# A change to a kernel

A Trainium2 kernel in raw Bass. Each change is traced through the code before it is run; then its result is given, and at the end why.

## The inputs

From the reference program:

~~~python
kernel_name = 'mk_metaformer_d1_conv_nchw256_r4_f57372'
_drawn_inputs = setup_inputs
def setup_inputs(seed: int=0):
    np.random.seed(seed)
    _w = jnp.asarray
    def _rec_inputs():
        import jax
        import jax.numpy as jnp
        _gk = jax.random.key(seed)
        x = -7.109e-05 + 0.9999 * jax.random.normal(jax.random.fold_in(_gk, 1), (16, 64, 32, 32), jnp.float32)
        return x
    x = _rec_inputs()
    def _L0_conv_setup():
        import jax, jax.numpy as jnp
        import numpy as np
        B, C, H, W_ = (16, 64, 32, 32)
        key = jax.random.key(seed)
        k1, k2 = jax.random.split(key)
        x = jax.random.normal(k1, (B, C, H, W_), dtype=jnp.float32)
        Wm = jax.random.normal(k2, (C, C), dtype=jnp.float32) * (1.0 / np.sqrt(C))
        b = jnp.zeros((C,), dtype=jnp.float32)
        return {'x': x, 'W': Wm, 'b': b}
    _L0_conv_all = _L0_conv_setup()
    _L0_conv_in = {k: v for k, v in _L0_conv_all.items() if k in ('W', 'b')}
    del _L0_conv_all
    def _L0_ffn_setup():
        import math
        import jax, jax.numpy as jnp
        import numpy as np
        CAPACITY_FACTOR = 1.25
        key = jax.random.key(seed)
        ks = jax.random.split(key, 5)
        B, L, D, F, E = (8, 2048, 64, 256, 8)
        h = jax.random.normal(ks[0], (B, L, D), dtype=jnp.float32)
        gate_w = jax.random.normal(ks[1], (D, E), dtype=jnp.float32) * 0.02
        gate_b = jnp.zeros((E,), dtype=jnp.float32)
        w1 = jax.random.normal(ks[2], (E, D, F), dtype=jnp.float32) * (1.0 / math.sqrt(D))
        b1 = jnp.zeros((E, F), dtype=jnp.float32)
        w2 = jax.random.normal(ks[3], (E, F, D), dtype=jnp.float32) * (1.0 / math.sqrt(F))
        b2 = jnp.zeros((E, D), dtype=jnp.float32)
        return {'h': h, 'gate_w': gate_w, 'gate_b': gate_b, 'w1': w1, 'b1': b1, 'w2': w2, 'b2': b2}
    _L0_ffn_all = _L0_ffn_setup()
    _L0_ffn_in = {k: v for k, v in _L0_ffn_all.items() if k in ('gate_w', 'gate_b', 'w1', 'b1', 'w2', 'b2')}
    del _L0_ffn_all
    return {'x': x, 'L0_conv_W': _L0_conv_in['W'], 'L0_conv_b': _L0_conv_in['b'], 'L0_ffn_gate_w': _L0_ffn_in['gate_w'], 'L0_ffn_gate_b': _L0_ffn_in['gate_b'], 'L0_ffn_w1': _L0_ffn_in['w1'], 'L0_ffn_b1': _L0_ffn_in['b1'], 'L0_ffn_w2': _L0_ffn_in['w2'], 'L0_ffn_b2': _L0_ffn_in['b2']}
def setup_inputs(seed=0):
    import zlib
    import numpy as np
    out = dict(_drawn_inputs(seed))
    spreads = {'L0_conv_b': (0.0, 0.529),
     'L0_ffn_gate_b': (0.0, 0.1),
     'L0_ffn_b1': (0.0, 0.8),
     'L0_ffn_b2': (0.0, 0.8)}
    factors = {}
    for name, (base, spread) in spreads.items():
        noise = np.random.default_rng([zlib.crc32(name.encode()), seed]).standard_normal(out[name].shape)
        drawn = base * np.exp(spread * noise) if base else spread * noise
        out[name] = jnp.asarray(drawn.astype(out[name].dtype))
    for name, factor in factors.items():
        out[name] = (out[name] * factor).astype(out[name].dtype)
    return out
~~~

## The kernel

This version passes the check below. Parts that the changes do not touch are left out, as marked.

~~~python
import concourse.bass as bass
from concourse import mybir
from contextlib import ExitStack
NB, C, HW = 16, 64, 1024
P = 128
NG = NB // 2
TT = HW // P
S = 2 * TT
E, F = 8, 256
NTOK = NB * HW
CAP = -(-NTOK * 5 // (4 * E))
SLOTS = E * CAP
ROW = C + 2
ST = CAP // P
UT = 4
NU = ST // UT
YG = 4
SIDE = 32
SURE = 1
class Group:
    def __init__(self, loop, offset):
        self.g = 2 * loop + offset
        self.u = offset % 2
        self.half = loop + offset // 2
class Turn:
    def __init__(self, loop, offset, front=True, back=True, ahead=True):
        self.i = 2 * loop + offset
        self.front = Group(loop, offset) if front else None
        self.back = Group(loop, offset - 1) if back else None
        self.ahead = Group(loop, offset + 1) if ahead else None
def unit_at(k, local):
    k, local = k + local // (2 * NU), local % (2 * NU)
    return k, local, 2 * NU * k + local, 2 * k + local // NU, local // NU, local % NU, local % 2
def build(nc, x, conv_w, conv_b, gate_w, gate_b, w1, b1, w2, b2, const, dft, out):
    fp32, bf16, u32, i32 = mybir.dt.float32, mybir.dt.bfloat16, mybir.dt.uint32, mybir.dt.int32
    ALU, ACT, AX = mybir.AluOpType, mybir.ActivationFunctionType, mybir.AxisListType
    slot_rows = nc.dram_tensor("slot_rows", (SLOTS, ROW), fp32, kind="Internal").ap()
    token_out = nc.dram_tensor("token_out", (NTOK, C), fp32, kind="Internal").ap()
    x_rows = x.rearrange("b c h w -> (b c) (h w)")
    out_rows = out.rearrange("b c h w -> (b c) (h w)")
    with ExitStack() as ctx:
        def sb(name, shape, dt=fp32):
            return ctx.enter_context(nc.sbuf_tensor(name, shape, dt))
        def ps(name, shape):
            return ctx.enter_context(nc.psum_tensor(name, shape, fp32))
        def sem(name):
            return ctx.enter_context(nc.semaphore(name))
        kc = sb("kc", [P, const.shape[1]])
# ... lines 49 to 53 left out
        ident, centre, before, ones, dft_rows, own_q, scan_keep, e_less_8, token_of = views
# ... lines 55 to 64 left out
        w1_in = [sb(f"w1_in{i}", [P, F]) for i in range(2)]
        w2_in = [sb(f"w2_in{i}", [P, 2, C]) for i in range(2)]
        b1_rows = sb("b1_rows", [2 * E, P])
        b1_cols = sb("b1_cols", [P, 2 * E])
        b1_in = [sb(f"b1_in{i}", [P, 2]) for i in range(2)]
        ident_b = sb("ident_b", [P, P], bf16)
        empty_row = sb("empty_row", [P, ST, ROW])
        zero_row = sb("zero_row", [P, S, C])
        x_in = [sb(f"x_in{i}", [P, HW]) for i in range(2)]
        sq1 = sb("sq1", [P, S, C])
        xn = sb("xn", [P, S, C])
        mix = sb("mix", [P, S, C])
        x1 = sb("x1", [P, S, C])
# ... lines 78 to 133 left out
        def flat(tile):
            return tile[:].rearrange("p s c -> p (s c)")[:, 0:HW]
        y_in = [x_in[0][:], x_in[1][:], flat(rows[0]), flat(rows[1])]
        o_sb = [flat(mix), flat(sq2), flat(x1), flat(xn)]
        psX = ps("psX", [P, HW])
        psC = ps("psC", [P, HW])
        psD = ps("psD", [P, HW])
        psT = ps("psT", [P, 512])
        psM = ps("psM", [P, 512])
# ... lines 143 to 145 left out
        p_cf = psT[:, 0:P]
        p_sf = psM[:, 0:C]
        p_log = psM[:, P:2 * P]
        p_base = psD[:, 512:512 + 2 * E]
        p_sum = psD[:, 512 + 2 * E:512 + 3 * E]
        centre_in = sem("centre_in")
        token_counted = sem("token_counted")
        const_in = sem("const_in")
        gw_zero = sem("gw_zero")
        eps_set = sem("eps_set")
        ident_ready = sem("ident_ready")
        all_sent = sem("all_sent")
        dispatching = sem("dispatching")
        scattering = sem("scattering")
        weights_in = sem("weights_in")
        b2_in = sem("b2_in")
# ... lines 162 to 168 left out
        x_turned = sem("x_turned")
# ... lines 170 to 188 left out
        x1_done = sem("x1_done")
# ... lines 190 to 228 left out
        N_CONST = 2 * 16
        N_WEIGHTS = 6 * 16
        N_SETUP = 4
        FIRST_STEPS = 7
        TURN_STEPS = 25
        LAST_STEPS = 18
        SET_STEPS = 4
        A_STEPS = SET_STEPS + FIRST_STEPS + (NG - 1) * TURN_STEPS - 1 + LAST_STEPS
        def wait_past(engine, semaphore, value):
            if not isinstance(value, int) or value > 0:
                engine.wait_ge(semaphore, value)
        def each_turn(engine, body):
            body(Turn(0, 0, back=False))
            body(Turn(0, 1))
            body(Turn(0, 2))
            with engine.Fori(1, NG // 2 - 1) as k:
                for o in range(2):
                    body(Turn(k, 1 + o))
            body(Turn(0, NG - 1, ahead=False))
            body(Turn(0, NG, front=False, ahead=False))
        def each_pair(engine, body):
            body(0, False)
            with engine.Fori(1, E // 2 - 1) as k:
                body(k, False)
            body(E // 2 - 1, True)
        FIRST, OTHERS = slice(0, UT), slice(UT, ST)
        def each_out(engine, body):
            for b in range(YG):
                body(b, 0, b)
            with engine.Fori(1, NG // YG) as k:
                for b in range(YG):
                    body(YG * k + b, k, b)
        block = ctx.enter_context(nc.Block())
        @block.sync
        def _(sp):
            sp.dma_start(kc[:, 0:2 * P], const[:, 0:2 * P]).then_inc(centre_in, 16)
            sp.dma_start(x_in[0][:], x_rows[0:P, :]).then_inc(x_loaded[0], 16)
            sp.dma_start(kc[:, 2 * P:], const[:, 2 * P:]).then_inc(const_in, 16)
            sp.dma_start(dft_cols[:], dft.rearrange("k (a n) -> k a n", a=2)).then_inc(const_in, 16)
            sp.dma_start(gb8[:], gate_b.partition_broadcast(P)).then_inc(weights_in, 16)
            sp.dma_start(cw[:], conv_w).then_inc(weights_in, 16)
            sp.dma_start(cb[:], conv_b.rearrange("(a n) -> a n", a=1)).then_inc(weights_in, 16)
# ... lines 271 to 279 left out
            def load_x(k, u):
                sp.wait_ge(x_turned, 2 * k + u + 1)
                sp.dma_start(x_in[u][:], x_rows[bass.ds((2 * k + u + 2) * P, P), :]).then_inc(x_loaded[u], 16)
            for u in range(2):
# ... lines 284 to 292 left out
            def load_slots(k, u):
                sp.dma_start(slot_in[u][:], slot_rows[bass.ds((2 * k + u) * CAP, CAP), :]
                             .rearrange("(j p) c -> p j c", p=P)).then_inc(slot_loaded[u], 16)
            def load_weights(k, u):
                e = 2 * k + u
                for a in range(2):
                    sp.dma_start(w1_in[u][a * C:(a + 1) * C, :], w1[bass.ds(e, 1), :, :]
                                 .rearrange("a d f -> (a d) f")).then_inc(w_loaded[u], 16)
                sp.dma_start(w2_in[u][:], w2[bass.ds(e, 1), :, :]
                             .rearrange("a (h f) c -> f (a h) c", h=2)).then_inc(w_loaded[u], 16)
# ... lines 303 to 306 left out
            first = slot_rows[0:CAP, :].rearrange("(j p) c -> p j c", p=P)
            sp.dma_start(slot_in[0][:, 0:UT, :], first[:, 0:UT, :]).then_inc(first_slots, 16)
            sp.dma_start(slot_in[0][:, UT:, :], first[:, UT:, :]).then_inc(slot_loaded[0], 16)
            load_slots(0, 1)
            with sp.Fori(0, E // 2 - 1) as k:
# ... lines 312 to 317 left out
            def load_y(g, u):
                sp.dma_start(y_in[u], token_out[bass.ds(g * S * P, S * P), :]
                             .rearrange("(p j) c -> p (j c)", p=P)).then_inc(y_loaded[u], 16)
# ... lines 321 to 332 left out
        def _(pool):
            nc.gpsimd.iota(token_i[:], pattern=[[1, S]], base=0, channel_multiplier=S).then_inc(token_counted, 1)
            pool.wait_ge(slot_init, E * 16)
            def start(work):
                pool.sem_inc(work, 1)
            last_slot = pool.alloc_register("last_slot")
            pool.reg_mov(last_slot, SLOTS - 1)
            last_token = pool.alloc_register("last_token")
            pool.reg_mov(last_token, NTOK - 1)
            def dispatch(T):
                G = T.back
                if G is None:
                    return
                pool.wait_ge(slots_done, G.g + 1)
                pool.wait_ge(rows_done, G.g + 1)
                pool.wait_ge(numbered, G.g + 1)
                start(dispatching)
                for s in range(S):
                    pool.indirect_dma_start(
                        out=slot_rows, out_offset=bass.IndirectOffsetOnAxis(ap=slots[G.u][:, s:s + 1], axis=0),
                        in_=rows[G.u][:, s, :], in_offset=None,
                        bounds_check=last_slot, oob_is_err=False).then_inc(rows_out[G.u], 16)
            each_turn(pool, dispatch)
            nc.gpsimd.memset(pool_mark[:], 0.0).then_inc(all_sent, 1)
            pool.wait_ge(token_init, NG * 16)
            pool.wait_ge(counts_ready, 1)
            sent = {b: pool.alloc_register(f"sent{b}") for b in range(SURE, NU)}
            for b in sent:
                pool.reg_mov(sent[b], 0)
            def landed(b):
                pool.wait_ge(y_out[b], sent[b])
                pool.sem_inc(y_free, 1)
            def pair(k, last):
                for local in range(2 * NU):
                    u, b = local // NU, local % NU
                    pool.wait_ge(y_done, 2 * NU * k + local + 1)
                    start(scattering)
                    ids = meta[u][:].bitcast(u32)
                    def scatter(i):
                        pool.indirect_dma_start(
                            out=token_out, out_offset=bass.IndirectOffsetOnAxis(ap=ids[:, UT * b + i, 1:2], axis=0),
                            in_=ys[b][:, i, :], in_offset=None,
                            bounds_check=last_token, oob_is_err=False).then_inc(y_out[b], 16)
                        if b >= SURE:
                            pool.reg_add(sent[b], sent[b], 16)
                    if b == SURE:
                        held = pool.value_load(counts_held[0:1, bass.ds(2 * k + u, 1)], min_val=0, max_val=NTOK)
                    for i in range(UT):
                        if b < SURE or i == 0:
                            scatter(i)
                        else:
                            with pool.If(held > P * (UT * b + i)):
                                scatter(i)
                    if b > SURE:
                        landed(b - 1)
                    elif b == 0 and not (isinstance(k, int) and k == 0 and local == 0):
                        landed(NU - 1)
            each_pair(pool, pair)
            landed(NU - 1)
        @block.scalar
        def _(act):
            act.preload_act_table_set("natural_log_exp_and_others")
            def square_ahead(G):
                act.wait_ge(x_centred, G.g + 1)
                wait_past(act, squares_summed[0], G.g)
                nc.scalar.activation(sq1[:].rearrange("p s c -> p (s c)"), psC[:], ACT.Square).then_inc(squared1, 1)
            def rough_root(G, norm):
                act.wait_ge(squares_summed[norm], G.g + 1)
                nc.scalar.activation(logvar[norm][:], squares[norm][:], ACT.Ln, bias=eps[norm][:, 0:1],
                                     scale=1.0 / C).then_inc(log_done[norm], 1)
                act.wait_ge(log_done[norm], G.g + 1)
                nc.scalar.activation(root[norm][:], logvar[norm][:], ACT.Exp, scale=-0.5).then_inc(root_done[norm], 1)
            def a_turn(T):
                i = T.i
                if T.front:
                    act.wait_ge(col_mm, i + 1)
                    nc.scalar.copy(col[:], p_col).then_inc(col_done, 1)
                if T.back:
                    rough_root(T.back, 1)
                if T.front:
                    act.wait_ge(freq_mm, i + 1)
                    nc.scalar.copy(row_freq[:], p_freq).then_inc(freq_done, 1)
                    nc.scalar.activation(cf_exp[:], p_z, ACT.Exp, bias=ncb[:, 0:1], scale=-1.0).then_inc(cf_exp_done, 1)
                    act.wait_ge(cf_col_done, i + 1)
                    nc.scalar.copy(colb[:], cf_col[:].unsqueeze(2).to_broadcast([C, 2, P])).then_inc(colb_done, 1)
                if T.back:
                    act.wait_ge(below_done, i)
                    nc.scalar.activation(expo[:], below[:], ACT.Exp).then_inc(exp_done, 1)
                if T.ahead:
                    square_ahead(T.ahead)
                for half in range(2):
                    if T.front:
                        if half == 0:
                            wait_past(act, x1_kept, i)
                        act.wait_ge(x1_turned, 2 * i + half + 1)
                        nc.scalar.copy(x1T[:, 512 * half:512 * (half + 1)], psT[:]).then_inc(x1T_done, 1)
                    if T.ahead and half == 0:
                        rough_root(T.ahead, 0)
                if T.front:
                    act.wait_ge(x1T_done, 2 * i + 2)
                    nc.scalar.copy(x1T_all[:, bass.ds(i, 1), :].rearrange("p a n -> p (a n)"),
                                   x1T[:]).then_inc(x1_kept, 1)
                    for half in range(2):
                        act.wait_ge(x1_centred, 2 * i + half + 1)
                        wait_past(act, squares_summed[1], i)
                        nc.scalar.activation(sq2[:, 8 * half:8 * half + 8, :].rearrange("p s c -> p (s c)"),
                                             psD[:, 512 * half:512 * (half + 1)], ACT.Square).then_inc(squared2, 1)
            act.wait_ge(eps_set, 2)
            square_ahead(Group(0, 0))
            rough_root(Group(0, 0), 0)
            act.wait_ge(setup_mm, N_SETUP)
            nc.scalar.copy(cgw[:], psM[:, 0:2 * E]).then_inc(setup_done, 1)
            nc.scalar.copy(cwT[:], psM[0:C, 64:64 + C]).then_inc(setup_done, 1)
            nc.scalar.mul(ncb[:], psM[0:C, 128:129], -1.0).then_inc(setup_done, 1)
            nc.scalar.copy(b1_cols[:], psM[:, 256:256 + 2 * E]).then_inc(setup_done, 1)
            each_turn(act, a_turn)
            def flatten(k, u, cols=slice(0, ST)):
                if cols.stop == UT:
                    act.wait_ge(first_slots, 16)
                else:
                    act.wait_ge(slot_loaded[u], 16 * (k + 1))
                wait_past(act, slots_turned, (2 * k + u - 1) * NU)
                nc.scalar.copy(x_flat[u][:, C * cols.start:C * cols.stop].rearrange("p (j c) -> p j c", c=C),
                               slot_in[u][:, cols, 0:C]).then_inc(x_first_flat if cols.stop == UT else x_flat_done, 1)
            def take_turned(k, local):
                k, local, n, e, u, j, w = unit_at(k, local)
                act.wait_ge(slots_turned, n + 1)
                wait_past(act, hid_mm, n - 1)
                nc.scalar.copy(xT[w][:], (psT, psM)[w][:, 0:2 * P]).then_inc(xT_done, 1)
            def relu(k, local):
                k, local, n, e, u, j, w = unit_at(k, local)
                if j == 0:
                    act.wait_ge(b1_done, e + 1)
                act.wait_ge(hid_mm, n + 1)
                wait_past(act, y_mm, n - 1)
                for half in range(2):
                    last = nc.scalar.activation(
                        hid[w][:, half, :, :],
                        (psX, psC)[w][:].rearrange("p (a h n) -> p h a n", a=2, h=2)[:, half, :, :],
                        ACT.Relu, bias=b1_in[u][:, half:half + 1])
                last.then_inc(hid_done, 1)
            def take_y(k, local):
                k, local, n, e, u, j, w = unit_at(k, local)
                act.wait_ge(y_mm, n + 1)
                wait_past(act, y_turned, n - 1)
                nc.scalar.copy(yT[w][:], psD[:, 512 * w:512 * w + 2 * P]).then_inc(yT_done, 1)
            flatten(0, 0, FIRST)
            take_turned(0, 0)
# ... lines 481 to 484 left out
            def pair(k, last):
                for local in range(2 * NU):
                    if not last or local + 2 < 2 * NU:
                        take_turned(k, local + 2)
                    if not last or local + 1 < 2 * NU:
                        relu(k, local + 1)
                    if not (isinstance(k, int) and k == 0 and local == 0):
                        take_y(k, local)
                    nk, nu = (k, 1) if local < NU else (k + 1, 0)
                    if local % NU == 1 and not (last and local >= NU):
                        flatten(nk, nu)
            each_pair(act, pair)
            def store(g, k, b):
                act.wait_ge(out_added, g + 1)
                act.dma_start(out_rows[bass.ds(g * P, P), :], o_sb[b]).then_inc(stored[b], 16)
            each_out(act, store)
        @block.vector
        def _(dve):
            nc.vector.memset(gw[:], 0.0).then_inc(gw_zero, 1)
            for norm, value in enumerate((1e-6, 1e-5)):
                nc.vector.memset(eps[norm][:], value).then_inc(eps_set, 1)
            nc.vector.memset(zero_row[:], 0.0).then_inc(empty_set, 1)
            nc.vector.memset(empty_row[:], 1.0).then_inc(empty_set, 1)
            nc.vector.memset(carry[:], 0.0).then_inc(dve_step, 1)
            dve.wait_ge(weights_in, N_WEIGHTS)
            nc.vector.tensor_copy(gb[:], gb8[:].unsqueeze(1).unsqueeze(3)
                                  .to_broadcast([P, 2, E, TT])).then_inc(dve_step, 1)
            dve.wait_ge(const_in, N_CONST)
            dve.wait_ge(token_counted, 1)
            nc.vector.tensor_copy(token_f[:], token_i[:]).then_inc(dve_step, 1)
            nc.vector.tensor_copy(ident_b[:], ident).then_inc(ident_ready, 1)
            dve.wait_ge(dve_step, SET_STEPS - 1)
            class Steps:
                def __init__(self, base):
                    self.base, self.n = base, 0
                def done(self, instruction):
                    instruction.then_inc(dve_step, 1)
                    self.n += 1
                    return self.n
                def wait(self, n):
                    dve.wait_ge(dve_step, self.base + n)
            def sum_squares(st, i, norm, eps_value):
                nc.vector.tensor_reduce(squares[norm][:], (sq1, sq2)[norm][:], AX.X, ALU.add).then_inc(
                    squares_summed[norm], 1)
                dve.wait_ge(squares_summed[norm], i + 1)
                return st.done(nc.vector.tensor_scalar(variance[norm][:], squares[norm][:], 1.0 / C, eps_value,
                                                       ALU.mult, ALU.add))
            def newton_step(st, i, norm):
                y, q = root[norm][:], newton[norm][:]
                dve.wait_ge(root_done[norm], i + 1)
                st.wait(st.done(nc.vector.tensor_tensor(q, y, y, ALU.mult)))
                st.wait(st.done(nc.vector.scalar_tensor_tensor(q, q, -0.5, variance[norm][:], ALU.mult, ALU.mult)))
                st.wait(st.done(nc.vector.scalar_tensor_tensor(rstd[norm][:], q, 1.5, y, ALU.add, ALU.mult)))
            def over_c(tile):
                return tile.unsqueeze(2).to_broadcast([P, S, C])
            def thc(tile):
                return tile.rearrange("p (t h) c -> p t h c", h=2)
            def ht_e(tile):
                return tile[:].rearrange("p h e t -> p h t e")
            def th(tile):
                return tile[:].rearrange("p (t h) -> p h t", h=2)
            def over_e(tile):
                return th(tile).unsqueeze(2).to_broadcast([P, 2, E, TT])
            def a_turn(T):
                if isinstance(T.i, int) and T.i == 0:
                    st = Steps(SET_STEPS)
                else:
                    st = Steps(SET_STEPS + FIRST_STEPS + TURN_STEPS * (T.i - 1) - (0 if T.front else 1))
                i = T.i
                if T.front:
                    newton_step(st, i, 0)
                    nc.vector.tensor_tensor(xn[:], psC[:].rearrange("p (s c) -> p s c", c=C), over_c(rstd[0][:]),
                                            ALU.mult).then_inc(xn_done, 1)
                    dve.wait_ge(xn_done, i + 1)
                    nc.vector.tensor_reduce(mean_n[:], xn[:], AX.X, ALU.add).then_inc(mean_done, 1)
                    dve.wait_ge(mean_done, i + 1)
                    nc.vector.tensor_tensor(mean_q[:], mean_n[:].unsqueeze(1).to_broadcast([P, 4, S]),
                                            own_q.unsqueeze(2).to_broadcast([P, 4, S]),
                                            ALU.mult).then_inc(mean_split, 1)
                if T.back:
                    dve.wait_ge(squared2, 2 * i)
                    sum_squares(st, i - 1, 1, 1e-5)
                    u = T.back.u
                    newton_step(st, i - 1, 1)
                    wait_past(dve, rows_out[u], T.back.half * S * 16)
                    nc.vector.tensor_tensor(rows[u][:, :, 0:C], psD[:].rearrange("p (s c) -> p s c", c=C),
                                            over_c(rstd[1][:]), ALU.mult).then_inc(rows_done, 1)
                    dve.wait_ge(logits_mm, i)
                    nc.vector.tensor_tensor(
                        lg[:].rearrange("p h e t -> p t h e"), p_log.rearrange("p (t h e) -> p t h e", t=TT, h=2),
                        rstd[1][:].rearrange("p (t h) -> p t h", h=2).unsqueeze(3).to_broadcast([P, TT, 2, E]),
                        ALU.mult).then_inc(logits_read, 1)
                    nc.vector.tensor_copy(rows[u][:].bitcast(u32)[:, :, C + 1], token_f[:]).then_inc(numbered, 1)
                    dve.wait_ge(logits_read, i)
                    st.wait(st.done(nc.vector.tensor_tensor(lgb[:], lg[:], gb[:], ALU.add)))
                    st.wait(st.done(nc.vector.tensor_reduce(th(top), ht_e(lgb), AX.X, ALU.max)))
                    nc.vector.tensor_tensor(below[:], lgb[:], over_e(top), ALU.subtract).then_inc(below_done, 1)
                if T.front:
                    dve.wait_ge(cf_exp_done, i + 1)
                    st.wait(st.done(nc.vector.tensor_scalar(cf_den[:], cf_exp[:], 1.0, None, ALU.add)))
                    nc.vector.reciprocal(cf_col[:], cf_den[:]).then_inc(cf_col_done, 1)
                if T.back:
                    dve.wait_ge(numbered, i)
                    st.done(nc.vector.tensor_scalar(token_f[:], token_f[:], float(S * P), None, ALU.add))
                    dve.wait_ge(below_done, i)
                    st.wait(st.done(nc.vector.scalar_tensor_tensor(
                        cand[:].rearrange("p h e t -> p (h e t)"), below[:].rearrange("p h e t -> p (h e t)"), 0.0,
                        e_less_8, ALU.is_equal, ALU.mult)))
                    st.wait(st.done(nc.vector.tensor_reduce(th(pick), ht_e(cand), AX.X, ALU.min)))
                    st.wait(st.done(nc.vector.tensor_tensor(hot[:], cand[:], over_e(pick), ALU.is_equal)))
                    nc.vector.tensor_tensor_scan(run[:].rearrange("p h e t -> p (h e t)"), scan_keep,
                                                 hot[:].rearrange("p h e t -> p (h e t)"), 0.0,
                                                 ALU.mult, ALU.add).then_inc(run_done, 1)
                    dve.wait_ge(exp_done, i)
                    st.wait(st.done(nc.vector.tensor_reduce(th(den), ht_e(expo), AX.X, ALU.add)))
                    st.done(nc.vector.reciprocal(rows[u][:, :, C], den[:]))
                if T.front:
                    dve.wait_ge(sf_mm, i + 1)
                    nc.vector.tensor_tensor(
                        sf_all[:], p_sf.rearrange("p (h q t) -> p h q t", h=2, q=4),
                        own_q.unsqueeze(1).unsqueeze(3).to_broadcast([P, 2, 4, TT]), ALU.mult).then_inc(sf_read, 1)
                    dve.wait_ge(sf_read, i + 1)
                    st.wait(st.done(nc.vector.tensor_reduce(th(sf), sf_all[:].rearrange("p h q t -> p h t q"),
# ... lines 608 to 612 left out
                    dve.wait_ge(cf_read, i + 1)
                    st.wait(st.done(nc.vector.tensor_tensor(mix[:], mix[:], xn[:], ALU.mult)))
                    dve.wait_ge(x_turned, i + 1)
                    wait_past(dve, x1_turned, 2 * i)
                    nc.vector.tensor_tensor(x1[:], mix[:], psX[:].rearrange("p (s c) -> p s c", c=C),
                                            ALU.add).then_inc(x1_done, 1)
                if T.ahead:
                    dve.wait_ge(squared1, i + 2)
                    sum_squares(st, i + 1, 0, 1e-6)
                if T.back:
                    dve.wait_ge(base_mm, i)
                    st.wait(st.done(nc.vector.tensor_tensor(
                        start[:], p_base.rearrange("p (h e) -> p h e", h=2),
                        carry[:].unsqueeze(1).to_broadcast([P, 2, E]), ALU.add)))
                    nc.vector.tensor_tensor(carry[:], carry[:], p_sum, ALU.add).then_inc(base_read, 1)
                    st.wait(st.done(nc.vector.tensor_tensor(
                        place[:], run[:], start[:].unsqueeze(3).to_broadcast([P, 2, E, TT]), ALU.add)))
                    st.wait(st.done(nc.vector.tensor_tensor(own[:], place[:], hot[:], ALU.mult)))
                    st.wait(st.done(nc.vector.tensor_reduce(th(rank), ht_e(own), AX.X, ALU.add)))
                    st.done(nc.vector.scalar_tensor_tensor(slot_f[:], pick[:], float(CAP), rank[:], ALU.mult, ALU.add))
                    st.wait(st.done(nc.vector.tensor_scalar(over[:], rank[:], float(CAP), float(1 << 20),
                                                            ALU.is_gt, ALU.mult)))
                    nc.vector.scalar_tensor_tensor(slots[u][:], slot_f[:], float(E * CAP - 1), over[:], ALU.add,
                                                   ALU.add).then_inc(slots_done, 1)
                assert st.n == (FIRST_STEPS if not T.back else LAST_STEPS if not T.front else
                                TURN_STEPS if T.ahead else TURN_STEPS - 1)
            st = Steps(SET_STEPS - 1)
            dve.wait_ge(squared1, 1)
            st.wait(sum_squares(st, 0, 0, 1e-6))
            each_turn(dve, a_turn)
            nc.vector.tensor_copy(counts_held[:], carry[:]).then_inc(counts_ready, 1)
            dve.wait_ge(b2_in, 16)
            def note(k, u):
                e = 2 * k + u
                dve.wait_ge(slot_loaded[u], 16 * (k + 1))
                for b in range(SURE):
                    wait_past(dve, y_out[b], (e - 1) * UT * 16)
                wait_past(dve, y_free, (e - 1) * (NU - SURE))
                nc.vector.tensor_copy(meta[u][:], slot_in[u][:, :, C:C + 2]).then_inc(meta_done, 1)
            def bias_ahead(k, u):
                nc.vector.tensor_copy(b1_in[u][:], b1_cols[:, bass.ds((2 * k + u) * 2, 2)]).then_inc(b1_done, 1)
# ... lines 654 to 669 left out
            def guard(k, local, st):
                k, local, n, e, u, j, w = unit_at(k, local)
                y = ys[local % NU]
                nc.vector.tensor_scalar(bad[:], y[:], 0.0, 0.0, ALU.mult, ALU.not_equal)
                nc.vector.tensor_scalar(neg[:], y[:], 0.0, -1e4, ALU.is_lt, ALU.mult)
                st.wait(st.done(nc.vector.tensor_scalar(pos[:], y[:], 0.0, 1e4, ALU.is_gt, ALU.mult)))
                st.wait(st.done(nc.vector.tensor_tensor(edge[:], neg[:], pos[:], ALU.add)))
            def replace(k, local):
                k, local, n, e, u, j, w = unit_at(k, local)
                flat = "p i c -> p (i c)"
                nc.vector.copy_predicated(ys[local % NU][:].rearrange(flat), bad[:].bitcast(u32).rearrange(flat),
                                          edge[:].rearrange(flat)).then_inc(y_done, 1)
# ... lines 682 to 698 left out
            def add_output(g, k, b):
                dve.wait_ge(out_turned, g + 1)
                wait_past(dve, stored[b], k * 16)
                nc.vector.tensor_tensor(
                    o_sb[b].rearrange("q (p t) -> q t p", t=TT),
                    (psX, psC)[b % 2][:].rearrange("q (t p) -> q t p", t=TT),
                    x1T_all[:, bass.ds(g, 1), :].rearrange("q a (t p) -> q (a t) p", t=TT),
                    ALU.add).then_inc(out_added, 1)
            each_out(dve, add_output)
        @block.tensor
        def _(pe):
            def pixels(G):
                return x_in[G.u][:].rearrange("q (p t) -> q t p", t=TT)
            def keep_busy(bank, times):
                for _ in range(times):
                    nc.tensor.matmul(bank[:, 0:4 * P], ident_b[:], ident_b[:].unsqueeze(1).to_broadcast([P, 4, P]),
                                     start=True, stop=True)
            def centre_ahead(G, half):
                if half == 0:
                    pe.wait_ge(x_loaded[G.u], 16 * (G.half + 1))
                    wait_past(pe, xn_done, G.g)
                for t in range(half * TT // 2, (half + 1) * TT // 2):
                    last = nc.tensor.matmul(psC[:, t * P:(t + 1) * P], pixels(G)[:, t, :], centre,
                                            start=True, stop=True)
                if half == 1:
                    last.then_inc(x_centred, 1)
            def a_turn(T):
                i = T.i
                if T.front:
                    pe.wait_ge(xn_done, i + 1)
                    wait_past(pe, x1T_done, 2 * i)
                    for h in range(2):
                        last = nc.tensor.matmul(p_col[:, h:h + 1], xn[0:1, h, :], ones[0:1, 0:1], start=True, stop=True)
                    last.then_inc(col_mm, 1)
                if T.back:
                    pe.wait_ge(sf_read, i)
                    for t in range(TT):
                        last = nc.tensor.matmul(p_log[:, t * 2 * E:(t + 1) * 2 * E], x1T[:, t * P:(t + 1) * P], cgw[:],
                                                start=True, stop=True)
                    last.then_inc(logits_mm, 1)
                if T.ahead:
                    centre_ahead(T.ahead, 0)
                if T.front:
                    pe.wait_ge(mean_split, i + 1)
                    pe.wait_ge(col_done, i + 1)
                    nc.tensor.matmul(p_freq, mean_q[:].rearrange("p q s -> p (q s)"), dft_rows, start=True, stop=True)
                    nc.tensor.matmul(p_z, cwT[:], col[:], start=True, stop=True).then_inc(freq_mm, 1)
                if T.ahead:
                    centre_ahead(T.ahead, 1)
                if T.front:
                    wait_past(pe, x1_done, i)
                    for t in range(TT):
                        last = nc.tensor.transpose(psX[:, t * P:(t + 1) * P], pixels(T.front)[:, t, :], ident)
                    last.then_inc(x_turned, 1)
                    pe.wait_ge(freq_done, i + 1)
                    wait_past(pe, logits_read, i)
                    for a in range(2):
                        last = nc.tensor.matmul(p_sf, row_freq[:, a * P:(a + 1) * P], dft_cols[:, a, :],
                                                start=(a == 0), stop=(a == 1))
                    last.then_inc(sf_mm, 1)
                    pe.wait_ge(colb_done, i + 1)
                    for h in range(2):
                        last = nc.tensor.matmul(p_cf[:, h * C:(h + 1) * C], colb[:, h, :], ident[0:C, 0:C],
                                                start=True, stop=True)
                    last.then_inc(cf_mm, 1)
                if T.back:
                    pe.wait_ge(run_done, i)
                    pe.wait_ge(rows_done, i)
                    counts = run[:].rearrange("p h e t -> p (h e) t")[:, :, TT - 1]
                    nc.tensor.matmul(p_base[:, 0:E], before, counts[:, 0:E], start=True, stop=True)
                    nc.tensor.matmul(p_base[:, E:], before, counts[:, E:], start=True, stop=False)
                    nc.tensor.matmul(p_base[:, E:], ones, counts[:, 0:E], start=False, stop=True)
                    nc.tensor.matmul(p_sum, ones, counts[:, 0:E], start=True, stop=False)
                    nc.tensor.matmul(p_sum, ones, counts[:, E:], start=False, stop=True).then_inc(base_mm, 1)
                if T.front:
                    pe.wait_ge(sf_read, i + 1)
                    keep_busy(psM, 12)
                    pe.wait_ge(x1_done, i + 1)
                    def turn_half(half):
                        for a in range(TT // 2):
                            t = half * TT // 2 + a
                            last = nc.tensor.transpose(psT[:, a * P:(a + 1) * P],
                                                       x1[:, 2 * t:2 * t + 2, :].rearrange("p s c -> p (s c)"), ident)
                        last.then_inc(x1_turned, 1)
                    def centre_half(half):
                        for t in range(half * TT // 2, (half + 1) * TT // 2):
                            last = nc.tensor.matmul(psD[:, t * P:(t + 1) * P], x1T[:, t * P:(t + 1) * P], centre,
                                                    start=True, stop=True)
                        last.then_inc(x1_centred, 1)
                    turn_half(0)
                    pe.wait_ge(x1T_done, 2 * i + 1)
                    turn_half(1)
                    centre_half(0)
                    wait_past(pe, base_read, i)
                    pe.wait_ge(x1T_done, 2 * i + 2)
                    centre_half(1)
            pe.wait_ge(centre_in, 16)
            for half in range(2):
                centre_ahead(Group(0, 0), half)
            pe.wait_ge(const_in, N_CONST)
            pe.wait_ge(weights_in, N_WEIGHTS)
            nc.tensor.matmul(psM[:, 0:2 * E], centre, gw[:], start=True, stop=True).then_inc(setup_mm, 1)
            nc.tensor.transpose(psM[0:C, 64:64 + C], cw[:], ident[0:C, 0:C]).then_inc(setup_mm, 1)
            nc.tensor.matmul(psM[0:C, 128:129], cb[:], ones[0:1, 0:1], start=True, stop=True).then_inc(setup_mm, 1)
            nc.tensor.transpose(psM[:, 256:256 + 2 * E], b1_rows[:], ident[0:2 * E, 0:2 * E]).then_inc(setup_mm, 1)
            pe.wait_ge(setup_done, N_SETUP)
            pe.wait_ge(ident_ready, 1)
            each_turn(pe, a_turn)
            def turn(k, local):
                k, local, n, e, u, j, w = unit_at(k, local)
                if isinstance(n, int) and n == 0:
                    pe.wait_ge(x_first_flat, 1)
                elif isinstance(n, int) and n == 1:
# ... lines 812 to 833 left out
            def down(k, local):
                k, local, n, e, u, j, w = unit_at(k, local)
                pe.wait_ge(hid_done, n + 1)
                wait_past(pe, y_read, n - 1)
                for half in range(2):
                    for a in range(2):
                        last = nc.tensor.matmul(psD[a * C:(a + 1) * C, 512 * w:512 * w + 2 * P], w2_in[u][:, half, :],
                                                hid[w][:, half, a, :], start=(half == 0), stop=(half == 1))
                last.then_inc(y_mm, 1)
            def back(k, local):
                k, local, n, e, u, j, w = unit_at(k, local)
                pe.wait_ge(yT_done, n + 1)
                for i in range(UT // 2):
                    at = 512 * w + 2 * P + i * P
                    last = nc.tensor.transpose(psD[:, at:at + P], yT[w][:, i * P:(i + 1) * P], ident)
                last.then_inc(y_turned, 1)
# ... lines 850 to 876 left out
            def turn_output(g, k, b):
                pe.wait_ge(y_loaded[b], 16 * (k + 1))
                wait_past(pe, out_added, g - 1)
                for t in range(TT):
                    last = nc.tensor.transpose((psX, psC)[b % 2][:, t * P:(t + 1) * P],
                                               y_in[b][:, t * P:(t + 1) * P], ident)
                last.then_inc(out_turned, 1)
            each_out(pe, turn_output)
_INS = ["x", "L0_conv_W", "L0_conv_b", "L0_ffn_gate_w", "L0_ffn_gate_b", "L0_ffn_w1", "L0_ffn_b1", "L0_ffn_w2",
# ... lines 886 to 889 left out
    ident = np.eye(P)
    same_half = (p[:, None] // C == p[None, :] // C)
    centre = ident - same_half / C
    before = (p[:, None] < p[None, :]).astype(float)
# ... lines 894 to 903 left out
    const = np.concatenate([ident, centre, before, ones, rows.reshape(P, -1), own_q, keep, e_less_8, token], 1)
# ... lines 905 to 911 left out
def kernel(**inputs):
# ... lines 913 to 918 left out
    const, dft = constants()
    for name, a in [(n, inputs[n]) for n in _INS] + [("const", const), ("dft", dft)]:
        a = _np.ascontiguousarray(a)
        arrays[f"in_{name}_dram"] = a
        args.append(nc.dram_tensor(f"in_{name}_dram", a.shape, _mybir.dt.from_np(a.dtype), kind="ExternalInput").ap())
    args.append(nc.dram_tensor("out_dram", (NB, C, 32, 32), _mybir.dt.float32, kind="ExternalOutput").ap())
# ... lines 925 to 928 left out
~~~

## The check

Each version is built for the chip and then run in the instruction-level simulator with its race detector on. The run must end, and the outputs must be finite and agree with the reference within bounds. A version can fail by a data race, a semaphore race, a deadlock, NaN or inf, wrong values, a read of memory that it has not written, or a refusal by the build. The simulator fills memory that was never written with NaN and refuses most reads of bytes that still belong to an earlier tile.

## Change 1, to the kernel above

~~~diff
--- before.py
+++ after.py
@@ -68,6 +68,7 @@
         b1_cols = sb("b1_cols", [P, 2 * E])
         b1_in = [sb(f"b1_in{i}", [P, 2]) for i in range(2)]
         ident_b = sb("ident_b", [P, P], bf16)
+        warm = sb("warm", [P, 4 * P], bf16)
         empty_row = sb("empty_row", [P, ST, ROW])
         zero_row = sb("zero_row", [P, S, C])
         x_in = [sb(f"x_in{i}", [P, HW]) for i in range(2)]
@@ -152,6 +153,7 @@
         token_counted = sem("token_counted")
         const_in = sem("const_in")
         gw_zero = sem("gw_zero")
+        warm_set = sem("warm_set")
         eps_set = sem("eps_set")
         ident_ready = sem("ident_ready")
         all_sent = sem("all_sent")
@@ -261,7 +263,6 @@
         block = ctx.enter_context(nc.Block())
         @block.sync
         def _(sp):
-            sp.dma_start(kc[:, 0:2 * P], const[:, 0:2 * P]).then_inc(centre_in, 16)
             sp.dma_start(x_in[0][:], x_rows[0:P, :]).then_inc(x_loaded[0], 16)
             sp.dma_start(kc[:, 2 * P:], const[:, 2 * P:]).then_inc(const_in, 16)
             sp.dma_start(dft_cols[:], dft.rearrange("k (a n) -> k a n", a=2)).then_inc(const_in, 16)
@@ -391,6 +392,7 @@
             landed(NU - 1)
         @block.scalar
         def _(act):
+            act.dma_start(kc[:, 0:2 * P], const[:, 0:2 * P]).then_inc(centre_in, 16)
             act.preload_act_table_set("natural_log_exp_and_others")
             def square_ahead(G):
                 act.wait_ge(x_centred, G.g + 1)
@@ -500,6 +502,7 @@
             each_out(act, store)
         @block.vector
         def _(dve):
+            nc.vector.memset(warm[:], 0.0).then_inc(warm_set, 1)
             nc.vector.memset(gw[:], 0.0).then_inc(gw_zero, 1)
             for norm, value in enumerate((1e-6, 1e-5)):
                 nc.vector.memset(eps[norm][:], value).then_inc(eps_set, 1)
@@ -551,7 +554,8 @@
                 else:
                     st = Steps(SET_STEPS + FIRST_STEPS + TURN_STEPS * (T.i - 1) - (0 if T.front else 1))
                 i = T.i
-                if T.front:
+                u = T.back.u if T.back else None
+                def normalise():
                     newton_step(st, i, 0)
                     nc.vector.tensor_tensor(xn[:], psC[:].rearrange("p (s c) -> p s c", c=C), over_c(rstd[0][:]),
                                             ALU.mult).then_inc(xn_done, 1)
@@ -561,10 +565,9 @@
                     nc.vector.tensor_tensor(mean_q[:], mean_n[:].unsqueeze(1).to_broadcast([P, 4, S]),
                                             own_q.unsqueeze(2).to_broadcast([P, 4, S]),
                                             ALU.mult).then_inc(mean_split, 1)
-                if T.back:
+                def choose():
                     dve.wait_ge(squared2, 2 * i)
                     sum_squares(st, i - 1, 1, 1e-5)
-                    u = T.back.u
                     newton_step(st, i - 1, 1)
                     wait_past(dve, rows_out[u], T.back.half * S * 16)
                     nc.vector.tensor_tensor(rows[u][:, :, 0:C], psD[:].rearrange("p (s c) -> p s c", c=C),
@@ -579,11 +582,11 @@
                     st.wait(st.done(nc.vector.tensor_tensor(lgb[:], lg[:], gb[:], ALU.add)))
                     st.wait(st.done(nc.vector.tensor_reduce(th(top), ht_e(lgb), AX.X, ALU.max)))
                     nc.vector.tensor_tensor(below[:], lgb[:], over_e(top), ALU.subtract).then_inc(below_done, 1)
-                if T.front:
+                def gate():
                     dve.wait_ge(cf_exp_done, i + 1)
                     st.wait(st.done(nc.vector.tensor_scalar(cf_den[:], cf_exp[:], 1.0, None, ALU.add)))
                     nc.vector.reciprocal(cf_col[:], cf_den[:]).then_inc(cf_col_done, 1)
-                if T.back:
+                def number():
                     dve.wait_ge(numbered, i)
                     st.done(nc.vector.tensor_scalar(token_f[:], token_f[:], float(S * P), None, ALU.add))
                     dve.wait_ge(below_done, i)
@@ -598,7 +601,7 @@
                     dve.wait_ge(exp_done, i)
                     st.wait(st.done(nc.vector.tensor_reduce(th(den), ht_e(expo), AX.X, ALU.add)))
                     st.done(nc.vector.reciprocal(rows[u][:, :, C], den[:]))
-                if T.front:
+                def mix_in():
                     dve.wait_ge(sf_mm, i + 1)
                     nc.vector.tensor_tensor(
                         sf_all[:], p_sf.rearrange("p (h q t) -> p h q t", h=2, q=4),
@@ -616,10 +619,10 @@
                     wait_past(dve, x1_turned, 2 * i)
                     nc.vector.tensor_tensor(x1[:], mix[:], psX[:].rearrange("p (s c) -> p s c", c=C),
                                             ALU.add).then_inc(x1_done, 1)
-                if T.ahead:
+                def square_next():
                     dve.wait_ge(squared1, i + 2)
                     sum_squares(st, i + 1, 0, 1e-6)
-                if T.back:
+                def place_rows():
                     dve.wait_ge(base_mm, i)
                     st.wait(st.done(nc.vector.tensor_tensor(
                         start[:], p_base.rearrange("p (h e) -> p h e", h=2),
@@ -634,6 +637,23 @@
                                                             ALU.is_gt, ALU.mult)))
                     nc.vector.scalar_tensor_tensor(slots[u][:], slot_f[:], float(E * CAP - 1), over[:], ALU.add,
                                                    ALU.add).then_inc(slots_done, 1)
+                first = isinstance(i, int) and i == 1
+                if T.front:
+                    normalise()
+                if T.back:
+                    choose()
+                if T.front:
+                    gate()
+                if T.back:
+                    number()
+                if first:
+                    place_rows()
+                if T.front:
+                    mix_in()
+                if T.ahead:
+                    square_next()
+                if T.back and not first:
+                    place_rows()
                 assert st.n == (FIRST_STEPS if not T.back else LAST_STEPS if not T.front else
                                 TURN_STEPS if T.ahead else TURN_STEPS - 1)
             st = Steps(SET_STEPS - 1)
@@ -722,8 +742,14 @@
                                             start=True, stop=True)
                 if half == 1:
                     last.then_inc(x_centred, 1)
+            def turn_x(G):
+                wait_past(pe, x1_done, G.g)
+                for t in range(TT):
+                    last = nc.tensor.transpose(psX[:, t * P:(t + 1) * P], pixels(G)[:, t, :], ident)
+                last.then_inc(x_turned, 1)
             def a_turn(T):
                 i = T.i
+                opening = isinstance(i, int) and i == 0
                 if T.front:
                     pe.wait_ge(xn_done, i + 1)
                     wait_past(pe, x1T_done, 2 * i)
@@ -736,20 +762,18 @@
                         last = nc.tensor.matmul(p_log[:, t * 2 * E:(t + 1) * 2 * E], x1T[:, t * P:(t + 1) * P], cgw[:],
                                                 start=True, stop=True)
                     last.then_inc(logits_mm, 1)
-                if T.ahead:
+                if T.ahead and not opening:
                     centre_ahead(T.ahead, 0)
                 if T.front:
                     pe.wait_ge(mean_split, i + 1)
                     pe.wait_ge(col_done, i + 1)
                     nc.tensor.matmul(p_freq, mean_q[:].rearrange("p q s -> p (q s)"), dft_rows, start=True, stop=True)
                     nc.tensor.matmul(p_z, cwT[:], col[:], start=True, stop=True).then_inc(freq_mm, 1)
-                if T.ahead:
+                if T.ahead and not opening:
                     centre_ahead(T.ahead, 1)
                 if T.front:
-                    wait_past(pe, x1_done, i)
-                    for t in range(TT):
-                        last = nc.tensor.transpose(psX[:, t * P:(t + 1) * P], pixels(T.front)[:, t, :], ident)
-                    last.then_inc(x_turned, 1)
+                    if not opening:
+                        turn_x(T.front)
                     pe.wait_ge(freq_done, i + 1)
                     wait_past(pe, logits_read, i)
                     for a in range(2):
@@ -761,6 +785,9 @@
                         last = nc.tensor.matmul(p_cf[:, h * C:(h + 1) * C], colb[:, h, :], ident[0:C, 0:C],
                                                 start=True, stop=True)
                     last.then_inc(cf_mm, 1)
+                if opening:
+                    for half in range(2):
+                        centre_ahead(T.ahead, half)
                 if T.back:
                     pe.wait_ge(run_done, i)
                     pe.wait_ge(rows_done, i)
@@ -772,7 +799,8 @@
                     nc.tensor.matmul(p_sum, ones, counts[:, E:], start=False, stop=True).then_inc(base_mm, 1)
                 if T.front:
                     pe.wait_ge(sf_read, i + 1)
-                    keep_busy(psM, 12)
+                    if not opening:
+                        keep_busy(psM, 12)
                     pe.wait_ge(x1_done, i + 1)
                     def turn_half(half):
                         for a in range(TT // 2):
@@ -792,9 +820,13 @@
                     wait_past(pe, base_read, i)
                     pe.wait_ge(x1T_done, 2 * i + 2)
                     centre_half(1)
+            pe.wait_ge(warm_set, 1)
+            for _ in range(9):
+                nc.tensor.matmul(psD[:, 0:4 * P], warm[:, 0:P], warm[:], start=True, stop=True)
             pe.wait_ge(centre_in, 16)
             for half in range(2):
                 centre_ahead(Group(0, 0), half)
+            turn_x(Group(0, 0))
             pe.wait_ge(const_in, N_CONST)
             pe.wait_ge(weights_in, N_WEIGHTS)
             nc.tensor.matmul(psM[:, 0:2 * E], centre, gw[:], start=True, stop=True).then_inc(setup_mm, 1)
~~~

### Trace

1. Hunks, in order.
- `warm` is added: SBUF [128, 512] bf16, 1024 bytes per partition.
- `warm_set` is a new semaphore.
- The DMA into `kc[:, 0:2 * P]`, incrementing `centre_in`, leaves the SP queue and becomes the first instruction of the scalar block.
- DVE gets a memset of `warm` as its first instruction.
- DVE `a_turn` is cut into `normalise`, `choose`, `gate`, `number`, `mix_in`, `square_next` and `place_rows`. At i == 1 `place_rows` runs before `mix_in`.
- PE gets `turn_x`. Group 0's turn of x moves to the prologue, and group 1's `centre_ahead` moves after `cf_mm` in turn 0.
- `keep_busy` is dropped in turn 0.
- Nine warm matmuls write `psD[:, 0:512]`.

2. `warm`. The writer is `nc.vector.memset(warm[:], 0.0).then_inc(warm_set, 1)`. The only readers are the nine matmuls, after `pe.wait_ge(warm_set, 1)`. Stationary [128,128] and moving [128,512] are both bf16, and the output of 512 fp32 is 2048 bytes, one bank. The next writer of that bank is `centre_half(0)`, on PE too, with `start=True`. No engine reads psD before `x1_centred`. This piece is sound.

3. The moved DMA: who reads `kc[:, 0:2 * P]`? `const = np.concatenate([ident, centre, before, ...], 1)` puts ident in columns 0 to 127 and centre in 128 to 255. The view list starts `ident, centre, before`; the slicing lines are left out, but `centre_in` and the DMA's 2 * P columns fit that order. So the moved DMA writes all of `ident` and `centre`.

4. PE readers. `pe.wait_ge(centre_in, 16)` stands ahead of the first `centre_ahead`, and `turn_x(Group(0, 0))`, the setup transposes and every later use of `ident` follow it in PE program order. They all see the full count of 16, from whichever queue it comes.

5. DVE reader. `nc.vector.tensor_copy(ident_b[:], ident).then_inc(ident_ready, 1)` reads columns 0 to 127. Waits ahead of it on DVE: `weights_in` 96, `const_in` 32, `token_counted` 1. None is `centre_in`. What ordered it before the change? SP issued the centre DMA first and `kc[:, 2 * P:]` after it on the same queue. Both have 128 partitions, so both use k = 16 engines. The Trainium skill's DMA page says each engine's semaphore write is strongly ordered and lands only after every earlier write from that SDMA engine. Reaching the full `const_in` count therefore implied that the ident bytes had landed.

6. After the change that chain is gone. ACT issues the centre DMA, while SP issues `x_in[0]`, `kc[:, 2 * P:]` and `dft_cols`. Nothing makes SP's issue follow ACT's, so the strong ordering has no "earlier" to rest on: the descriptors of the two queues interleave on the engines in any order.

7. Can another wait supply the edge? `token_counted` comes from Pool's iota, which waits on nothing. `weights_in` is incremented by DMAs on SP; three are printed without waits, and the other lines (271 to 279) are left out, so they are not guessed at. An edge would need a wait there on something derived from `centre_in`. The printed carriers are PE's `x_centred` and what follows it. DVE's first wait on such a product is `dve.wait_ge(squared1, 1)`, which stands after the ident copy. On the printed lines, the DMA's write of `kc[:, 0:128]` and DVE's read of it are unordered.

8. Consequence of losing the race: the copy into `ident_b` would read unwritten bytes. Its printed use is `keep_busy(psM, 12)`, filler over psM. In practice DVE also waits for eight later transfers, so stale bytes are unlikely; the missing order holds on every schedule.

9. PE turn 0 against deadlock. Does `centre_ahead(Group(0, 1))` after `cf_mm` stall anyone? PE waits `freq_done` 1 and `colb_done` 1; ACT gives both before `square_ahead(T.ahead)`, which waits `x_centred` 2. PE then delivers `x_centred` 2 after `x_loaded[1]` 16 and `xn_done` 1. DVE's `mix_in` needs `sf_mm`, the cf result and `x_turned` 1, all issued by then; `squared1` 2 follows. PE's `sf_read` 1 and `x1_done` 1 come from `mix_in`. No cycle.

10. `turn_x(Group(0, 0))` early. `wait_past(pe, x1_done, 0)` emits nothing. x_in[0] was awaited in `centre_ahead` with `x_loaded[0]` 16. `x_turned` 1 releases `load_x(0, 0)` over x_in[0]; group 0's centring matmuls precede the transposes on PE, and matmuls complete in program order. Group 1 reads x_in[1]. Later turns keep one increment each, so counts 1 to 16 stay aligned.

11. `place_rows` early at i = 1. It waits `base_mm` 1. PE reaches that after `x1_done` 1, `freq_done` 2, `logits_read` 1, `colb_done` 2, `run_done` 1 and `rows_done` 1, all reached before DVE's `mix_in` of turn 1. `sf_read` 2 is waited on only after `base_mm`. `colb` needs `cf_col_done` 2 from `gate`, earlier on DVE. `number` needs `exp_done` 1, which ACT gives without `mix_in`. The `st.n` total is unchanged, and `st.wait` uses running counts in the new order, so the step values still match.

12. Dropping `keep_busy` in turn 0 removes writes only; its neighbouring `sf_read` wait stays.

13. Weighing. The reorderings close. The moved DMA takes away the queue order on which the DVE ident copy rested, and no printed wait replaces it. The forecast is a data race on `kc[:, 0:128]` between the ACT-queue DMA write and DVE's `tensor_copy(ident_b[:], ident)`, met in the preamble.

Verdict before the run: it fails with a data race (chance of passing: 9 in 100).

### Result

The version failed with a data race.

~~~text
RaceCondition: Single-core race (core 0)
READ(kc) without proper synchronization with prior op WRITE(kc) that updates centre_in to 16, but this READ only waited on centre_in >= 0. The prior op is SDMA packets on HWDGE queue of Activation (qActDynamicHW) engines 0,1,2,3,4,5,6,7,8,9,10,11,12,13,14,15 (#0 on engine 0).
Prior Instruction I-1064 : ACT DMACopy out=[dt.float32@kc_set:[[1044, 128], [1, 256]]] in=[dt.float32@in_const_dram_set:[[1044, 128], [1, 256]]] queue=qActDynamicHW mode=Copy oob_is_err=True cce_op=AluOpType.bypass single_packet=False ant_dge_precooked=True  update:S[centre_in]+=16
Current Instruction I-1723 : DVE TensorCopy out=[dt.bfloat16@ident_b_set:[[128, 128], [1, 128]]] in=[dt.float32@kc_set:[[1044, 128], [1, 128]]]  update:S[ident_ready]++1
~~~

## Trying a fix

Step 5 of the trace found this fault: I-1064 is the ACT-queue write of `kc` columns 0 to 255, and I-1723 is DVE's `ident_b` copy, whose wait on `centre_in` stands at 0. A `centre_in` wait of 16 before that copy supplies the order and keeps the DMA on ACT.

~~~diff
--- before.py
+++ after.py
@@ -516,4 +516,5 @@
             dve.wait_ge(token_counted, 1)
             nc.vector.tensor_copy(token_f[:], token_i[:]).then_inc(dve_step, 1)
+            dve.wait_ge(centre_in, 16)
             nc.vector.tensor_copy(ident_b[:], ident).then_inc(ident_ready, 1)
             dve.wait_ge(dve_step, SET_STEPS - 1)
~~~

DVE now waits for the full 16 of `centre_in` before reading `ident`. ACT issues that DMA first and without a wait, so no cycle arises, and no count changes. PE's readers already wait for 16. A second race hidden by the first, in the reordered turn 0 or at `place_rows`, is the remaining risk; the trace's steps 9 to 11 speak against it. Chance of passing: 85 in 100.

The patched version passed the check.

The run confirms that the wait closes the race and that the reordered turns pass together; it tests no reordering alone, and the patched version was not run on a chip. The patch cures the fault and takes back no part of the change. It gives up only the freedom of DVE's `ident_b` copy, and of what follows it on DVE, to run before that DMA lands. The printed PE readers of `ident` and `centre` already follow `pe.wait_ge(centre_in, 16)`.

## Why change 1 failed

The deciding rule is the one on the Trainium skill's DMA page: the completion semaphore's full increment is the ordering that a kernel author has. Before the change, SP's issue order and the strongly ordered semaphore writes of the later `const_in` copy protected the DVE read; with two issuing engines, "earlier" is no longer fixed.

On a chip the read could likewise precede the write. The printed use of `ident_b` is `keep_busy`, whose psM contents are later overwritten, so harm to the output is not settled; not run.

The trace in hindsight. Steps 5 to 7 decided it: they named the DVE read, the lost SP order and the absent wait. Step 10 has a wrong number where it says "counts 1 to 16 stay aligned": `NG = NB // 2` is 8 and `x_turned` rises once for each group (group 0's in the prologue), so the counts run 1 to 8. The conclusion there is unaffected. Step 12 is wrong where it says that dropping `keep_busy` "removes writes only": the dropped matmuls also read `ident_b`. Removing those reads adds no hazard. The patched version keeps every reordering, so the doubts of steps 9 to 12 are settled for the simulator. Step 3 inferred the view columns from the order of `const` and of the view list, since the slicing lines are left out; the message's read at the start of `kc` bears it out for `ident`. Step 7 left open possible waits on unseen SP lines, and the message shows that none helped.

To carry over. When a DMA moves to another issuing queue, list every reader of its bytes on every engine, and check that each is still ordered after its completion, by a wait for its full count or through a chain of other waits. A later DMA of the old queue no longer gives that order.
